# A change to a kernel

A Trainium2 kernel in raw Bass. Each change is traced through the code before it is run; then its result is given, and at the end why.

## The inputs

From the reference program:

~~~python
kernel_name = 'mk_prb_d1_jaxref_r8_f8fe02'
_drawn_inputs = setup_inputs
def setup_inputs(seed: int=0):
    np.random.seed(seed)
    _w = jnp.asarray
    def _L0_attn_setup():
        import jax, jax.numpy as jnp
        import numpy as np
        B, N, D = (2, 1024, 128)
        H = 16
        HD = D // H
        EPS = 1e-06
        def _feature_map(a):
            return jax.nn.elu(a) + 1.0
        key = jax.random.key(seed)
        ks = jax.random.split(key, 5)
        scale = 1.0 / np.sqrt(D)
        return {'x': jax.random.normal(ks[0], (B, N, D), dtype=jnp.float32), 'Wq': jax.random.normal(ks[1], (D, D), dtype=jnp.float32) * scale, 'Wk': jax.random.normal(ks[2], (D, D), dtype=jnp.float32) * scale, 'Wv': jax.random.normal(ks[3], (D, D), dtype=jnp.float32) * scale, 'Wo': jax.random.normal(ks[4], (D, D), dtype=jnp.float32) * scale}
    _L0_attn_in = _L0_attn_setup()
    def _L0_ffn_setup():
        import jax, jax.numpy as jnp
        import numpy as np
        E, D, F = (8, 128, 512)
        B, S = (4, 256)
        def _layernorm(x, g, b, eps=1e-05):
            mu = jnp.mean(x, axis=-1, keepdims=True)
            var = jnp.var(x, axis=-1, keepdims=True)
            return (x - mu) * jax.lax.rsqrt(var + eps) * g + b
        key = jax.random.key(seed)
        ks = jax.random.split(key, 5)
        return {'input_features': jax.random.normal(ks[0], (B, S, D), jnp.float32), 'centroids': jax.random.normal(ks[1], (E, D), jnp.float32) * 0.1, 'ln_g': jnp.ones((E, D), jnp.float32), 'ln_b': jnp.zeros((E, D), jnp.float32), 'w1': jax.random.normal(ks[2], (E, F, D), jnp.float32) * (1.0 / np.sqrt(D).astype(np.float32)), 'b1': jnp.zeros((E, F), jnp.float32), 'w2': jax.random.normal(ks[3], (E, D, F), jnp.float32) * (1.0 / np.sqrt(F).astype(np.float32)), 'b2': jnp.zeros((E, D), jnp.float32)}
    _L0_ffn_in = _L0_ffn_setup()
    _d = {'L0_attn_x': _L0_attn_in['x'], 'L0_attn_Wq': _L0_attn_in['Wq'], 'L0_attn_Wk': _L0_attn_in['Wk'], 'L0_attn_Wv': _L0_attn_in['Wv'], 'L0_attn_Wo': _L0_attn_in['Wo'], 'L0_ffn_centroids': _L0_ffn_in['centroids'], 'L0_ffn_ln_g': _L0_ffn_in['ln_g'], 'L0_ffn_ln_b': _L0_ffn_in['ln_b'], 'L0_ffn_w1': _L0_ffn_in['w1'], 'L0_ffn_b1': _L0_ffn_in['b1'], 'L0_ffn_w2': _L0_ffn_in['w2'], 'L0_ffn_b2': _L0_ffn_in['b2']}
    _x0 = _d['L0_attn_x']
    _d['L0_attn_x'] = jax.random.normal(jax.random.fold_in(jax.random.key(seed), 1), (16, 256, 128), dtype=_x0.dtype)
    del _x0
    return _d
def setup_inputs(seed=0):
    import zlib
    import numpy as np
    out = dict(_drawn_inputs(seed))
    spreads = {'L0_ffn_ln_g': (1.0, 0.2),
     'L0_ffn_ln_b': (0.0, 0.276),
     'L0_ffn_b1': (0.0, 0.284),
     'L0_ffn_b2': (0.0, 0.1)}
    factors = {'L0_attn_Wq': 7.135, 'L0_attn_Wk': 3.773}
    for name, (base, spread) in spreads.items():
        noise = np.random.default_rng([zlib.crc32(name.encode()), seed]).standard_normal(out[name].shape)
        drawn = base * np.exp(spread * noise) if base else spread * noise
        out[name] = jnp.asarray(drawn.astype(out[name].dtype))
    for name, factor in factors.items():
        out[name] = (out[name] * factor).astype(out[name].dtype)
    return out
~~~

## The kernel

This version passes the check below. Parts that the changes do not touch are left out, as marked.

~~~python
import concourse.bass as bass
from concourse import mybir
from contextlib import ExitStack
def linear_attention_and_routed_experts(
    nc, x_dram, wq_dram, wk_dram, wv_dram, wo_dram, cent_dram, g_dram, b_dram, w1_dram, b1_dram, w2_dram, b2_dram, out_dram,
):
    f32, bf16, f16, i32 = mybir.dt.float32, mybir.dt.bfloat16, mybir.dt.float16, mybir.dt.int32
    ALU = mybir.AluOpType
    ACT = mybir.ActivationFunctionType
    AX = mybir.AxisListType
    P = 128
    NB, NS, D = x_dram.shape
    NTOK = NB * NS
    NT = NTOK // P
    TB = NS // P
    _, FC, E = b1_dram.shape
    F = FC * P
    H = 16
    HD = D // H
    KVW = D + H
    NSTEP = NT + E - 1
    ZW = D + 4
    AT_C, AT_ALPHA = D, D + 1
    EPS_LN, EPS_ATT = 1e-5, 1e-6
    CHUNK = (0, 8, 20, 32)
    NCH = len(CHUNK) - 1
    TC = 12
    X_FIRST = 4
    TG = 4
    XN_POOL = 1
    CHOOSE = (0, 16, 28, 32)
    STORES = 4
    NG = NT // TG
    LAG = 1
    V_BANKS = 3
    K_BANKS = 4
    TOKENS_AT = 10
    KV_PER_BANK = 3
    AHEAD = 4
    W1_RING = 8
    PARTS = 4
    TH = NT // PARTS
    PER_WORD = 3
    TURN = 3
    LOOK = 3
    ZT_RING = 3
    FFN_AT = NB
    G_TWO = (2, 5, 8, 11, 14)
    S_TWO = (3, 6)
    PIECES = 8
    TP = NT // PIECES
    TO_TILES = 1.5 * P * 2.0 ** 23
    WORDS = NSTEP // PER_WORD
    assert D == P and TB == 2 and NSTEP == WORDS * PER_WORD and 8 * NT <= 256 and E == 8
    x_t = x_dram.rearrange("b (p j) d -> p b j d", p=P)
    out_t = out_dram.rearrange("b (p j) d -> p b j d", p=P)
    z_dram = nc.dram_tensor("z_rows", (NTOK, ZW), f32, kind="Internal").ap()
    z_t = z_dram.rearrange("(b p j) d -> p b j d", p=P, j=TB)
    out_rows = out_dram.rearrange("b n d -> (b n) d")
    ctx = ExitStack()
    with ctx:
        def sb(name, shape, dt=f32):
            return ctx.enter_context(nc.sbuf_tensor(name, shape, dt))
        def sem(name):
            return ctx.enter_context(nc.semaphore(name))
        bank = [ctx.enter_context(nc.psum_tensor(f"bank{i}", [P, 512], f32)) for i in range(8)]
        RANKS, TOKENS, KV = 7, 7, (5, 6, 4, 5, 6, 4)
        ZT, HT = 0, 5
        wq, wk, wo = (sb(n, [P, D]) for n in ("wq", "wk", "wo"))
        cent_wv = sb("cent_wv", [P, E + D])
        ln_g, ln_b = sb("ln_g", [P, E]), sb("ln_b", [P, E])
        w2 = sb("w2", [P, E * FC * D])
        b1 = sb("b1", [P, FC, E])
        b2 = sb("b2", [P, E * D])
        ident = sb("ident", [P, P])
        head_mask = sb("head_mask", [P, KVW])
        before = sb("before", [P, P], bf16)
        ones = sb("ones", [P, P], bf16)
        lane_neg = sb("lane_neg", [P, P, NT], f16)
        lane_row = sb("lane_row", [P, P], bf16)
        tile_start = sb("tile_start", [P, NT, NT], f16)
        start_row = sb("start_row", [P, NT], bf16)
        token_no = sb("token_no", [P, NT])
        token_half = sb("token_half", [P, NT], f16)
        rank_e = sb("rank_e", [P, E, NT])
        ones_f = sb("ones_f", [P, E * NT])
        reach = sb("reach", [P, NSTEP, E - 1])
        step_8 = sb("step_8", [1, NSTEP])
        step_pos = sb("step_pos", [P, NSTEP])
        place_in_word = sb("place_in_word", [1, PER_WORD])
        x = sb("x", [P, NT, D])
        xn = sb("xn", [P, NT, ZW])
        rows = sb("rows", [P, NT, ZW])
        xnT = sb("xnT", [P, NT * P])
        stats = sb("stats", [P, NT, 6])
        ms_a, ms_b = sb("ms_a", [P, 3, TC]), sb("ms_b", [P, TC])
        mean, var, var_half = (sb(n, [P, NT]) for n in ("mean", "var", "var_half"))
        log_var, rough = sb("log_var", [P, NT]), sb("rough", [P, NT])
        nw_a, nw_b = sb("nw_a", [P, TC]), sb("nw_b", [P, TC])
        rstd = sb("rstd", [P, NT])
        var_2, var_2_half, log_2, rough_2, sq_2, nw_2, rstd_2 = (
# ... lines 102 to 125 left out
        v_all = sb("v_all", [P, NT, E + KVW])
        feat_k = sb("feat_k", [P, NT, D])
        w1_now = feat_k
        kv_all = sb("kv_all", [P, NB, KVW])
        k_neg, k_exp = sb("k_neg", [P, 2, TB * P]), sb("k_exp", [P, K_BANKS, TB * P])
        q_neg, q_exp = k_neg, k_exp
        feat_q = sb("feat_q", [P, 2, TB * P])
        den, rden = sb("den", [P, TB, H]), sb("rden", [P, TB, H])
# ... lines 134 to 142 left out
        x_in = [sem(f"x_in{c}") for c in range(NCH)]
        cent_wv_in, small_in, bias_in, attw_in, w2_in = (sem(n) for n in ("cent_wv_in", "small_in", "bias_in", "attw_in", "w2_in"))
        w1_in = [sem(f"w1_in{i}") for i in range(W1_RING)]
        z_out = sem("z_out")
# ... lines 147 to 151 left out
            sem(n) for n in ("aug_ready", "rows_ready", "lane_full", "starts_full"))
        stat_done, chain, var_ready, log_ready, rough_ready = (sem(n) for n in ("stat_done", "chain", "var_ready", "log_ready", "rough_ready"))
        xn_by_dve, xn_by_pool, rstd_ready, eps_ready = sem("xn_by_dve"), sem("xn_by_pool"), sem("rstd_ready"), sem("eps_ready")
        var_2_ready, log_2_ready, rough_2_ready = sem("var_2_ready"), sem("log_2_ready"), sem("rough_2_ready")
        xt_done, xnT_ready = sem("xt_done"), sem("xnT_ready")
        route, max_ready, sig_exp, chosen_ready, meta_ready = (
            sem(n) for n in ("route", "max_ready", "sig_exp", "chosen_ready", "meta_ready"))
        ranks_done, tok_done, index_ready, expert_ready = (sem(n) for n in ("ranks_done", "tok_done", "index_ready", "expert_ready"))
        lane_ready, tile_val_ready, own_ready = sem("lane_ready"), sem("tile_val_ready"), sem("own_ready")
        v_done, v_copied = sem("v_done"), sem("v_copied")
        k_done, k_neg_ready, k_exp_ready, k_summed, kv_done, kv_ready = (
            sem(n) for n in ("k_done", "k_neg_ready", "k_exp_ready", "k_summed", "kv_done", "kv_ready"))
        q_done, q_neg_ready, q_exp_ready, q_ready = (sem(n) for n in ("q_done", "q_neg_ready", "q_exp_ready", "q_ready"))
        num_done, den_ready, rden_ready, heads_ready = (sem(n) for n in ("num_done", "den_ready", "rden_ready", "heads_ready"))
        ht_done, ht_copied, att_done, base_ready = (sem(n) for n in ("ht_done", "ht_copied", "att_done", "base_ready"))
        scaled_ready = sem("scaled_ready")
        turn_done, rowsT_ready, zt_ready, h_done, h_ready, y_done, y_own_ready, weight_ready, y_ready = (
            sem(n) for n in ("turn_done", "rowsT_ready", "zt_ready", "h_done", "h_ready", "y_done", "y_own_ready", "weight_ready", "y_ready"))
        block = ctx.enter_context(nc.Block(no_gpsimd_drain=True))
        def chunk_of(t):
            return [t < end for end in CHUNK[1:]].index(True)
        def wait_for(eng, s, n):
            if n > 0:
                eng.wait_ge(s, n)
        def hidden_bank(s):
            return 3 - s % 2
        def y_bank(s):
            return 7 - s % 2
        def q_bank(b):
            return bank[1 if b % 2 else 3]
        def num_bank(b):
            return bank[4 if b % 2 else 7]
        def out_bank(b):
            return bank[{NB - 3: 1, NB - 2: 4, NB - 1: 1}.get(b, 2 if b % 2 else 6)]
        def w1_place(s):
            return w1_now[:, s % W1_RING * FC:(s % W1_RING + 1) * FC, :]
        def one(v, i):
            return v[:, bass.ds(i, 1), 0:D].rearrange("p a d -> p (a d)")
        class Steps:
            def __init__(self, eng):
                self.eng, self.loaded = eng, {}
            def word(self, s):
                w = s // PER_WORD
                if w not in self.loaded:
                    self.loaded[w] = self.eng.value_load(word[0:1, w:w + 1], min_val=0, max_val=256 ** PER_WORD - 1)
                return self.loaded[w], 8 * (s % PER_WORD)
            def expert(self, s):
                v, at = self.word(s)
                return (v >> at) & 7 if at else v & 7
            def tile(self, s):
                v, at = self.word(s)
                return (v >> (at + 3)) & 31
        @block.sync
        def _(sp):
            def load_x(first_t, last_t):
                pairs = slice(first_t // TB, last_t // TB)
                return sp.dma_start(x[:, first_t:last_t, :].rearrange("p (b j) d -> p b j d", j=TB), x_t[:, pairs, :, :])
            load_x(0, X_FIRST).then_inc(x_first_in, 16)
            for c in range(NCH):
                load_x(X_FIRST if c == 0 else CHUNK[c], CHUNK[c + 1]).then_inc(x_in[c], 16)
            sp.dma_start(cent_wv[:, 0:E], cent_dram).then_inc(cent_wv_in, 16)
            sp.dma_start(cent_wv[:, E:E + D], wv_dram).then_inc(cent_wv_in, 16)
            for dst, src in ((wk, wk_dram), (wq, wq_dram), (wo, wo_dram)):
                sp.dma_start(dst[:, :], src).then_inc(attw_in, 16)
            for dst, src in ((ln_g, g_dram), (ln_b, b_dram)):
                sp.dma_start(dst[:, :], src).then_inc(small_in, 16)
            sp.dma_start(b1[:, :, :], b1_dram).then_inc(bias_in, 16)
            sp.dma_start(b2[:, :], b2_dram.rearrange("e d -> (e d)").partition_broadcast(P)).then_inc(bias_in, 16)
            sp.dma_start(w2[:, :], w2_dram).then_inc(w2_in, 16)
            sp.wait_ge(aug_ready, 2)
            sp.wait_ge(meta_ready, 2)
            sp.wait_ge(xn_by_pool, NG)
            sp.wait_ge(xn_by_dve, NG)
            for c in range(STORES):
                pairs = slice(c * NB // STORES, (c + 1) * NB // STORES)
                part = slice(c * NT // STORES, (c + 1) * NT // STORES)
                sp.dma_start(z_t[:, pairs, :, :], xn[:, part, :].rearrange("p (b j) d -> p b j d", j=TB)).then_inc(z_out, 16)
            def fetch_w1(s):
                e = steps.expert(s)
                wait_for(sp, h_done, s - W1_RING + 1)
                sp.dma_start(w1_place(s).rearrange("p c d -> p (c d)"), w1_dram[:, bass.ds(e * F, F)]).then_inc(w1_in[s % W1_RING], 16)
            def store_base(c):
                part = slice(c * TP, (c + 1) * TP)
                sp.wait_ge(base_ready, (c + 1) * TP // TB)
                sp.dma_start(out_t[:, c * TP // TB:(c + 1) * TP // TB, :, :],
                             x[:, part, :].rearrange("p (b j) d -> p b j d", j=TB)).then_inc(base_out, 16)
            sp.wait_ge(expert_ready, 1)
            sp.wait_ge(kv_done, NB)
# ... lines 240 to 249 left out
        def _(pool):
            g = nc.gpsimd
            fine = {"allow_small_or_imprecise_dtypes": True}
            g.iota(lane_row[:, :], pattern=[[-1, P]], base=0, channel_multiplier=0, **fine).then_inc(rows_ready, 1)
            g.iota(start_row[:, :], pattern=[[P, NT]], base=0, channel_multiplier=0, **fine).then_inc(rows_ready, 1)
# ... lines 255 to 284 left out
            g.memset(xn[:, :, AT_ALPHA + 1:ZW], 0.0).then_inc(aug_ready, 1)
            def normalise(gr):
                pool.wait_ge(rstd_ready, chunk_of(gr * TG) + 1)
                for t in range((gr + 1) * TG - XN_POOL, (gr + 1) * TG):
                    last = g.tensor_scalar(xn[:, t, 0:D], x[:, t, :], mean[:, t:t + 1], rstd[:, t:t + 1], ALU.subtract, ALU.mult)
                last.then_inc(xn_by_pool, 1)
            for gr in range(NG):
                normalise(gr)
            def gather(t):
                wait_for(pool, gather_in[t % AHEAD], 16 * (t // AHEAD))
                g.indirect_dma_start(
                    out=rows[:, t, :], out_offset=None, in_=z_dram,
                    in_offset=bass.IndirectOffsetOnAxis(ap=token_at[:, t:t + 1], axis=0),
                ).then_inc(gather_in[t % AHEAD], 16)
            def scatter_added(t):
                pool.wait_ge(y_ready, min(t + E, NSTEP))
                g.indirect_dma_start(
                    out=out_rows, out_offset=bass.IndirectOffsetOnAxis(ap=token_at[:, t:t + 1], axis=0),
                    in_=rows[:, t, 0:D], in_offset=None, compute_op=ALU.add,
                ).then_inc(y_out, 16)
            for b in range(NB):
                pool.wait_ge(k_exp_ready, b + 1)
                two = feat_k[:, TB * b:TB * (b + 1), :].rearrange("p j d -> p (j d)")
                g.tensor_tensor(two, two, k_exp[:, b % K_BANKS, :], ALU.add).then_inc(k_summed, 1)
            pool.wait_ge(z_out, 16 * STORES)
            pool.wait_ge(index_ready, 1)
# ... lines 311 to 317 left out
                    gather(next(gathers))
            for s in range(E):
                pool.wait_ge(h_done, s + 1)
                gather(next(gathers))
                if s in S_TWO:
                    pool.wait_ge(turn_done, s + LOOK + 2)
                    gather(next(gathers))
            pool.wait_ge(base_out, 16 * PIECES)
            for t in range(NT):
                scatter_added(t)
        @block.scalar
        def _(act):
            a = nc.scalar
            def rough_rstd(c):
                part = slice(CHUNK[c], CHUNK[c + 1])
                act.wait_ge(var_ready, c + 1)
                a.activation(log_var[:, part], var[:, part], ACT.Ln, bias=eps_ln[:, 0:1]).then_inc(log_ready, 1)
                act.wait_ge(log_ready, c + 1)
                a.activation(rough[:, part], log_var[:, part], ACT.Exp, scale=-0.5).then_inc(rough_ready, 1)
            def rough_rstd_2():
                act.wait_ge(var_2_ready, 1)
                a.activation(log_2[:, :], var_2[:, :], ACT.Ln).then_inc(log_2_ready, 1)
                act.wait_ge(log_2_ready, 1)
                a.activation(rough_2[:, :], log_2[:, :], ACT.Exp, scale=-0.5).then_inc(rough_2_ready, 1)
            def copy_xnT(gr):
                act.wait_ge(xt_done, gr + 1)
                a.activation(xnT[:, gr * TG * P:(gr + 1) * TG * P], bank[gr % 2][:, :], ACT.Copy).then_inc(xnT_ready, 1)
            def expand_lanes():
                act.wait_ge(rows_ready, 1)
                a.activation(lane_neg[:, :, :], lane_row[:, :].unsqueeze(2).to_broadcast([P, P, NT]), ACT.Copy).then_inc(lane_full, 1)
            def copy_v(b):
                act.wait_ge(v_done, b + 1)
                a.activation(v_all[:, TB * b:TB * (b + 1), 0:E + D],
                             bank[2 + b % V_BANKS][:, 0:TB * (E + D)].rearrange("p (j d) -> p j d", j=TB), ACT.Copy).then_inc(v_copied, 1)
            act.wait_ge(rows_ready, 1)
            a.activation(warm[:, :], lane_row[:, 0:1], ACT.Exp)
            expand_lanes()
            act.wait_ge(eps_ready, 1)
            rough_rstd(0)
            copy_xnT(0)
            copy_xnT(1)
            copy_v(0)
            copy_v(1)
            rough_rstd(1)
            for gr in range(2, NG + LAG):
                if gr < NG:
                    copy_xnT(gr)
                if gr == 3:
                    rough_rstd(2)
                for j in range(TG // TB):
                    copy_v((gr - LAG) * TG // TB + j)
                if gr == 6:
                    rough_rstd_2()
            act.wait_ge(max_ready, len(CHOOSE) - 1)
            a.activation(alpha_e[:, :], aff_max[:, :], ACT.Exp, scale=-1.0).then_inc(sig_exp, 1)
            def exp_of_k(b):
                part, neg = b % K_BANKS, b % 2
                act.wait_ge(k_done, b + 1)
                wait_for(act, k_summed, b - K_BANKS + 1)
                a.activation(k_neg[:, neg, :], bank[part][:, 0:TB * P], ACT.Relu, scale=-1.0).then_inc(k_neg_ready, 1)
                a.activation(feat_k[:, TB * b:TB * (b + 1), :].rearrange("p j d -> p (j d)"), bank[part][:, 0:TB * P], ACT.Relu)
                act.wait_ge(k_neg_ready, b + 1)
                a.activation(k_exp[:, part, :], k_neg[:, neg, :], ACT.Exp, scale=-1.0).then_inc(k_exp_ready, 1)
            for b in range(NB):
                exp_of_k(b)
            def exp_of_q(b, par):
                act.wait_ge(q_done, b + 1)
                wait_for(act, q_ready, b - 1)
                a.activation(q_neg[:, par, :], q_bank(b)[:, 0:TB * P], ACT.Relu, scale=-1.0).then_inc(q_neg_ready, 1)
                act.wait_ge(q_neg_ready, b + 1)
                a.activation(q_exp[:, par, :], q_neg[:, par, :], ACT.Exp, scale=-1.0).then_inc(q_exp_ready, 1)
            def copy_headsT(b, par):
                act.wait_ge(ht_done, b + 1)
                a.activation(headsT[:, par, :], bank[HT][:, 0:TB * P], ACT.Copy).then_inc(ht_copied, 1)
            def hidden(s, par, e):
                act.wait_ge(h_done, s + 1)
                for c in range(FC):
                    last = a.activation(hT[:, par, c * P:(c + 1) * P], bank[hidden_bank(s)][:, c * P:(c + 1) * P], ACT.Relu,
                                        bias=b1[:, c, bass.ds(e, 1)])
                last.then_inc(h_ready, 1)
            def copy_rowsT(t):
                act.wait_ge(turn_done, t + 1)
                a.activation(rowsT[:, t, 0:D], bank[ZT][:, 0:P], ACT.Copy).then_inc(rowsT_ready, 1)
            act.wait_ge(k_summed, NB - 2)
            act.wait_ge(bias_in, 16 * 2)
            act.wait_ge(expert_ready, 1)
            steps = Steps(act)
            steps.word(0)
            for j in range(FFN_AT + NSTEP):
                s = j - FFN_AT
                if j < NB:
                    exp_of_q(j, j % 2)
                if 0 <= s + LOOK < NT:
                    copy_rowsT(s + LOOK)
                if s >= 0:
                    hidden(s, s % 2, steps.expert(s))
                if 0 <= j - 2 < NB:
                    copy_headsT(j - 2, j % 2)
                if 0 <= s + 1 < NSTEP:
                    steps.word(s + 1)
        @block.tensor
        def _(pe):
            t_ = nc.tensor
            pe.wait_ge(ident_ready, 1)
            def transpose_x(gr):
                pe.wait_ge(xn_by_dve, gr + 1)
                pe.wait_ge(xn_by_pool, gr + 1)
                wait_for(pe, xnT_ready, gr - 1)
                for j in range(TG):
                    last = t_.transpose(bank[gr % 2][:, j * P:(j + 1) * P], xn[:, gr * TG + j, 0:D], ident[:, :])
                last.then_inc(xt_done, 1)
            def values(b):
                pe.wait_ge(xnT_ready, TB * b // TG + 1)
                wait_for(pe, v_copied, b - V_BANKS + 1)
                for j in range(TB):
                    t = TB * b + j
                    last = t_.matmul(bank[2 + b % V_BANKS][:, j * (E + D):(j + 1) * (E + D)], xnT[:, t * P:(t + 1) * P], cent_wv[:, :],
                                     start=True, stop=True)
                last.then_inc(v_done, 1)
            for gr in range(NG):
                transpose_x(gr)
                if gr == LAG:
                    pe.wait_ge(cent_wv_in, 16 * 2)
                for b in range((gr - LAG) * TG // TB, (gr - LAG + 1) * TG // TB):
                    if b >= 0:
                        values(b)
            for b in range((NG - LAG) * TG // TB, NB):
                values(b)
            def ranks():
                pe.wait_ge(const_ready, 6)
                pe.wait_ge(chosen_ready, 1)
                hot = chosen[:, :, :].rearrange("p e t -> p (e t)")
                t_.matmul(bank[RANKS][:, 0:E * NT], before[:, :], hot, start=True, stop=True)
                t_.matmul(bank[RANKS][:, E * NT:2 * E * NT], ones[:, :], hot, start=True, stop=True).then_inc(ranks_done, 1)
            def tokens():
                pe.wait_ge(tile_val_ready, 1)
                for t in range(NT):
                    if t % TH == 0:
                        pe.wait_ge(lane_ready, t // TH + 1)
                    last = t_.matmul(bank[TOKENS][:, 0:NT], lane_hot[:, :, t], tile_val[:, :, t],
                                     start=(t == 0), stop=(t == NT - 1))
                last.then_inc(tok_done, 1)
            def project_k(b):
                pe.wait_ge(xnT_ready, NG)
                wait_for(pe, k_exp_ready, b - K_BANKS + 1)
                if 2 <= b < K_BANKS:
                    pe.wait_ge(v_copied, NB)
                for j in range(TB):
                    t = TB * b + j
                    last = t_.matmul(bank[b % K_BANKS][:, j * P:(j + 1) * P], xnT[:, t * P:(t + 1) * P], wk[:, :], start=True, stop=True)
                last.then_inc(k_done, 1)
            def keys_values(b):
                pe.wait_ge(k_summed, b + 1)
                wait_for(pe, kv_ready, (b // KV_PER_BANK - len(KV) // 2 + 1) * KV_PER_BANK)
                at = b % KV_PER_BANK * KVW
                for j in range(TB):
                    last = t_.matmul(bank[KV[b // KV_PER_BANK]][:, at:at + KVW], feat_k[:, TB * b + j, :], v_all[:, TB * b + j, E:E + KVW],
                                     start=(j == 0), stop=(j == TB - 1))
                last.then_inc(kv_done, 1)
            def project_q(b):
                wait_for(pe, q_ready, b - 1)
                t_.matmul(q_bank(b)[:, 0:TB * P], wq[:, :], xnT[:, b * (TB * P):(b + 1) * (TB * P)], start=True, stop=True)\
                  .then_inc(q_done, 1)
            def num(b, par):
                pe.wait_ge(q_ready, b + 1)
                pe.wait_ge(kv_ready, NB)
                if b == 0:
                    pe.wait_ge(index_ready, 1)
                wait_for(pe, heads_ready, b - 1)
                for j in range(TB):
                    mm = t_.matmul(num_bank(b)[:, j * KVW:(j + 1) * KVW], feat_q[:, par, j * P:(j + 1) * P], kv_all[:, b, :],
                                   start=True, stop=True)
                mm.then_inc(num_done, 1)
            def turn_heads(b, par):
                pe.wait_ge(heads_ready, b + 1)
                wait_for(pe, ht_copied, b)
                for j in range(TB):
                    mm = t_.transpose(bank[HT][:, j * P:(j + 1) * P], heads[:, par, j, :], ident[:, :])
                mm.then_inc(ht_done, 1)
            def out_project(b, par):
                pe.wait_ge(ht_copied, b + 1)
                wait_for(pe, base_ready, b - 1)
                if b == NB - 2:
                    pe.wait_ge(heads_ready, NB)
                for j in range(TB):
                    mm = t_.matmul(out_bank(b)[:, j * D:(j + 1) * D], headsT[:, par, j * P:(j + 1) * P], wo[:, :],
                                   start=True, stop=True)
                mm.then_inc(att_done, 1)
            def turn_rows(t):
                pe.wait_ge(scaled_ready, t + 1)
                wait_for(pe, rowsT_ready, t)
                t_.transpose(bank[ZT][:, 0:P], scaled[:, t % TURN, :], ident[:, :]).then_inc(turn_done, 1)
            def hidden(s, par):
                pe.wait_ge(zt_ready, s + 1)
                pe.wait_ge(w1_in[s % W1_RING], 16 * (s // W1_RING + 1))
                if s == 1:
                    pe.wait_ge(base_ready, NB - 4)
                for c in range(FC):
                    last = t_.matmul(bank[hidden_bank(s)][:, c * P:(c + 1) * P], w1_now[:, s % W1_RING * FC + c, :], zT[:, s % ZT_RING, :],
                                     start=True, stop=True)
                last.then_inc(h_done, 1)
            def second(s, par, e):
                pe.wait_ge(h_ready, s + 1)
                wait_for(pe, y_own_ready, s - 1)
                if s == 0:
                    pe.wait_ge(heads_ready, NB - 1)
                if s == 1:
                    pe.wait_ge(base_ready, NB - 3)
                for c in range(FC):
                    last = t_.matmul(bank[y_bank(s)][:, 0:D], hT[:, par, c * P:(c + 1) * P],
                                     w2[:, bass.ds(e * (FC * D) + c * D, D)], start=(c == 0), stop=(c == FC - 1))
                last.then_inc(y_done, 1)
            pe.wait_ge(attw_in, 16 * 3)
            pe.wait_ge(aug_ready, 1)
            for b in range(K_BANKS):
                project_k(b)
            ranks()
            for b in range(NB - 1):
                if b + K_BANKS < NB:
                    project_k(b + K_BANKS)
                keys_values(b)
                if b == TOKENS_AT:
                    tokens()
            pe.wait_ge(k_exp_ready, NB)
            project_q(0)
            keys_values(NB - 1)
            pe.wait_ge(expert_ready, 1)
            steps = Steps(pe)
            steps.word(0)
            pe.wait_ge(w2_in, 16)
            for j in range(1, FFN_AT + NSTEP + 1):
                s = j - FFN_AT
                if j < NB:
                    project_q(j)
                if 0 <= s + LOOK < NT:
                    turn_rows(s + LOOK)
                if j - 1 < NB:
                    num(j - 1, (j - 1) % 2)
                if 0 <= s < NSTEP:
                    hidden(s, s % 2)
                if 0 <= j - 2 < NB:
                    turn_heads(j - 2, j % 2)
                if s >= 1:
                    second(s - 1, (s - 1) % 2, steps.expert(s - 1))
                if 0 <= j - 3 < NB:
                    out_project(j - 3, (j - 3) % 2)
        @block.vector
        def _(dve):
            v_ = nc.vector
            def statistics(c):
                if c < NCH:
                    dve.wait_ge(x_in[c] if c else x_first_in, 16)
                    for t in range(CHUNK[c], CHUNK[c + 1]):
                        if t == X_FIRST:
                            dve.wait_ge(x_in[c], 16)
                        ins = v_.bn_stats(stats[:, t, :], x[:, t, :])
                        if t == CHUNK[c + 1] - 1:
                            ins.then_inc(stat_done, 1)
                        yield
            chained = [0]
            def step(ins, filling):
                chained[0] += 1
                ins.then_inc(chain, 1)
                next(filling, None)
                dve.wait_ge(chain, chained[0])
            def moments(c, filling):
                part = slice(CHUNK[c], CHUNK[c + 1])
                n = CHUNK[c + 1] - CHUNK[c]
                st = stats[:, part, :]
                dve.wait_ge(stat_done, c + 1)
                v_.tensor_tensor(ms_a[:, 0, 0:n], st[:, :, 1], st[:, :, 4], ALU.add)
                v_.tensor_tensor(ms_a[:, 1, 0:n], st[:, :, 1], st[:, :, 4], ALU.subtract)
                step(v_.tensor_tensor(ms_a[:, 2, 0:n], st[:, :, 2], st[:, :, 5], ALU.add), filling)
                v_.tensor_scalar(mean[:, part], ms_a[:, 0, 0:n], 0.5, None, ALU.mult)
                step(v_.scalar_tensor_tensor(ms_b[:, 0:n], ms_a[:, 1, 0:n], 0.25, ms_a[:, 1, 0:n], ALU.mult, ALU.mult), filling)
                v_.scalar_tensor_tensor(var[:, part], ms_a[:, 2, 0:n], 1.0 / D, ms_b[:, 0:n], ALU.mult, ALU.add).then_inc(var_ready, 1)
            def rsqrts(c, filling):
                part = slice(CHUNK[c], CHUNK[c + 1])
                n = CHUNK[c + 1] - CHUNK[c]
                next(filling, None)
                next(filling, None)
                dve.wait_ge(var_ready, c + 1)
                v_.tensor_scalar(var_half[:, part], var[:, part], -0.5, -0.5 * EPS_LN, ALU.mult, ALU.add)
                next(filling, None)
                dve.wait_ge(rough_ready, c + 1)
                step(v_.tensor_tensor(nw_a[:, 0:n], rough[:, part], rough[:, part], ALU.mult), filling)
                step(v_.tensor_tensor(nw_b[:, 0:n], nw_a[:, 0:n], var_half[:, part], ALU.mult), filling)
                v_.scalar_tensor_tensor(rstd[:, part], nw_b[:, 0:n], 1.5, rough[:, part], ALU.add, ALU.mult).then_inc(rstd_ready, 1)
                next(filling, None)
                dve.wait_ge(rstd_ready, c + 1)
            def normalise(c):
                for t in range(CHUNK[c], CHUNK[c + 1]):
                    if t % TG < TG - XN_POOL:
                        ins = v_.tensor_scalar(xn[:, t, 0:D], x[:, t, :], mean[:, t:t + 1], rstd[:, t:t + 1], ALU.subtract, ALU.mult)
                        if t % TG == TG - XN_POOL - 1:
                            ins.then_inc(xn_by_dve, 1)
                        yield
            def finish(work):
                for _ in work:
                    pass
# ... lines 618 to 634 left out
            def second_norm():
                dve.wait_ge(var_2_ready, 1)
                v_.tensor_scalar(var_2_half[:, :], var_2[:, :], -0.5, None, ALU.mult)
                v_.scalar_tensor_tensor(spread[:, :], var[:, :], EPS_LN, rstd[:, :], ALU.add, ALU.mult)
                dve.wait_ge(rough_2_ready, 1)
                step(v_.tensor_tensor(sq_2[:, :], rough_2[:, :], rough_2[:, :], ALU.mult), nothing)
                step(v_.tensor_tensor(nw_2[:, :], sq_2[:, :], var_2_half[:, :], ALU.mult), nothing)
                step(v_.scalar_tensor_tensor(rstd_2[:, :], nw_2[:, :], 1.5, rough_2[:, :], ALU.add, ALU.mult), nothing)
                v_.tensor_tensor(xn[:, :, AT_C], spread[:, :], rstd_2[:, :], ALU.mult).then_inc(meta_ready, 1)
            steps_done = [0]
            def then(ins):
                steps_done[0] += 1
                ins.then_inc(route, 1)
                dve.wait_ge(route, steps_done[0])
            ahead = upto[:, 0:E * NT].rearrange("p (e t) -> p e t", e=E)
            rank_p = bank[RANKS][:, 0:E * NT].rearrange("p (e t) -> p e t", e=E)
            def choose(c):
                part = slice(CHOOSE[c], CHOOSE[c + 1])
                n = CHOOSE[c + 1] - CHOOSE[c]
                aff = v_all[:, part, 0:E]
                dve.wait_ge(v_copied, CHOOSE[c + 1] // TB)
                v_.tensor_reduce(aff_max[:, part], aff, AX.X, ALU.max).then_inc(max_ready, 1)
                dve.wait_ge(max_ready, c + 1)
                if c == 0:
                    dve.wait_ge(const_ready, 4)
                then(v_.tensor_tensor(rt_a[:, :, part], aff.rearrange("p t e -> p e t"),
                                      aff_max[:, part].unsqueeze(1).to_broadcast([P, E, n]), ALU.is_equal))
                then(v_.tensor_tensor(rt_b[:, :, part], rt_a[:, :, part], rank_e[:, :, part], ALU.mult))
                then(v_.tensor_reduce(first[:, part], rt_b[:, :, part].rearrange("p e t -> p t e"), AX.X, ALU.max))
                last = v_.tensor_tensor(chosen[:, :, part], rank_e[:, :, part], first[:, part].unsqueeze(1).to_broadcast([P, E, n]), ALU.is_equal)
                if c == len(CHOOSE) - 2:
                    last.then_inc(chosen_ready, 1)
            def weights():
                dve.wait_ge(sig_exp, 1)
                then(v_.tensor_scalar(alpha_1[:, :], alpha_e[:, :], 1.0, None, ALU.add))
                v_.reciprocal(xn[:, :, AT_ALPHA:AT_ALPHA + 1], alpha_1[:, :].unsqueeze(2)).then_inc(meta_ready, 1)
            def positions():
                dve.wait_ge(ranks_done, 1)
                total_p = bank[RANKS][:, E * NT:2 * E * NT]
                then(v_.tensor_tensor_scan(upto[:, 1:], ones_f[:, :], total_p, 0.0, ALU.mult, ALU.add))
                then(v_.tensor_tensor(rt_b[:, :, :], ahead, rank_p, ALU.add))
                then(v_.tensor_tensor(rt_a[:, :, :], rt_b[:, :, :], chosen[:, :, :], ALU.mult))
                then(v_.tensor_reduce(pos[:, :], rt_a[:, :, :].rearrange("p e t -> p t e"), AX.X, ALU.add))
                then(v_.tensor_scalar(pos_up[:, :], pos[:, :], -(P - 1) / 2.0, TO_TILES, ALU.add, ALU.add))
                v_.tensor_scalar(hi[:, :], pos_up[:, :], -TO_TILES, None, ALU.add)
                then(v_.scalar_tensor_tensor(lo_neg[:, :], pos_up[:, :], -TO_TILES, pos[:, :], ALU.add, ALU.subtract))
            def hot_tiles():
                dve.wait_ge(starts_full, 2)
                then(v_.tensor_tensor(tile_hot[:, :, :], tile_start[:, :, :], hi[:, :].unsqueeze(1).to_broadcast([P, NT, NT]), ALU.is_equal))
                v_.tensor_tensor(tile_val[:, :, :], tile_hot[:, :, :], token_half[:, :].unsqueeze(1).to_broadcast([P, NT, NT]), ALU.mult)\
                  .then_inc(tile_val_ready, 1)
            def hot_lanes(h):
                dve.wait_ge(lane_full, 1)
                part = slice(h * TH, (h + 1) * TH)
                v_.tensor_tensor(lane_hot[:, :, part], lane_neg[:, :, part], lo_neg[:, part].unsqueeze(1).to_broadcast([P, P, TH]),
                                 ALU.is_equal).then_inc(lane_ready, 1)
            def slot_tokens():
                dve.wait_ge(tok_done, 1)
                v_.tensor_scalar(token_at[:, :], bank[TOKENS][:, 0:NT], float(NTOK // 2), None, ALU.add).then_inc(index_ready, 1)
            def staircase():
                dve.wait_ge(const_ready, 14)
                then(v_.tensor_scalar(starts[:, :], upto[:, NT:(E - 1) * NT + 1:NT], float(NTOK - 1), None, ALU.min))
                then(v_.tensor_tensor(past[:, :, :], reach[:, :, :], starts[:, :].unsqueeze(1).to_broadcast([P, NSTEP, E - 1]), ALU.is_gt))
                v_.tensor_reduce(ex_f[:, :], past[:, :, :], AX.X, ALU.add).then_inc(own_ready, 1)
            def words():
                dve.wait_ge(own_ready, 1)
                then(v_.scalar_tensor_tensor(code[:, :], ex_f[0:1, :], -7.0, step_8[:, :], ALU.mult, ALU.add))
                then(v_.tensor_tensor(code_p[:, :].rearrange("p (w j) -> p w j", j=PER_WORD),
                                      code[:, :].rearrange("p (w j) -> p w j", j=PER_WORD),
                                      place_in_word[:, :].unsqueeze(1).to_broadcast([1, WORDS, PER_WORD]), ALU.mult))
                then(v_.tensor_reduce(word_f[:, :], code_p[:, :].rearrange("p (w j) -> p w j", j=PER_WORD), AX.X, ALU.add))
                v_.tensor_copy(word[:, :], word_f[:, :]).then_inc(expert_ready, 1)
            def owners():
                then(v_.scalar_tensor_tensor(row_pos[:, :], ex_f[:, :], -float(P), step_pos[:, :], ALU.mult, ALU.add))
                then(v_.tensor_tensor(past[:, :, :], row_pos[:, :].unsqueeze(2).to_broadcast([P, NSTEP, E - 1]),
                                      upto[:, NT:(E - 1) * NT + 1:NT].unsqueeze(1).to_broadcast([P, NSTEP, E - 1]), ALU.is_ge))
                then(v_.tensor_reduce(row_ex[:, :], past[:, :, :], AX.X, ALU.add))
                v_.tensor_tensor(own[:, :], row_ex[:, :], ex_f[:, :], ALU.is_equal).then_inc(own_ready, 1)
# ... lines 713 to 722 left out
            def mask_kv(g):
                some = slice(g * KV_PER_BANK, min((g + 1) * KV_PER_BANK, NB))
                n = some.stop - some.start
                dve.wait_ge(kv_done, some.stop)
                v_.tensor_tensor(kv_all[:, some, :], bank[KV[g]][:, 0:n * KVW].rearrange("p (b c) -> p b c", c=KVW),
                                 head_mask[:, :].unsqueeze(1).to_broadcast([P, n, KVW]), ALU.mult).then_inc(kv_ready, n)
            hot_lanes(0)
# ... lines 730 to 741 left out
            mask_kv(5)
            def scale(t):
                dve.wait_ge(gather_in[t % AHEAD], 16 * (t // AHEAD + 1))
                wait_for(dve, turn_done, t - TURN + 1)
                v_.tensor_scalar(scaled[:, t % TURN, :], rows[:, t, 0:D], rows[:, t, AT_C:AT_C + 1], None, ALU.mult).then_inc(scaled_ready, 1)
            def features_q(b, par):
                dve.wait_ge(q_exp_ready, b + 1)
                wait_for(dve, num_done, b - 1)
                v_.scalar_tensor_tensor(feat_q[:, par, :], q_bank(b)[:, 0:TB * P], 0.0, q_exp[:, par, :], ALU.max, ALU.add)\
                  .then_inc(q_ready, 1)
            def divide(b, par, between):
                dve.wait_ge(num_done, b + 1)
                nd = num_bank(b)[:, 0:TB * KVW].rearrange("p (j c) -> p j c", j=TB)
                v_.tensor_scalar(den[:, :, :], nd[:, :, D:KVW], EPS_ATT, None, ALU.add).then_inc(den_ready, 1)
                between()
                dve.wait_ge(den_ready, b + 1)
                v_.reciprocal(rden[:, :, :], den[:, :, :]).then_inc(rden_ready, 1)
                wait_for(dve, ht_done, b - 1)
                dve.wait_ge(rden_ready, b + 1)
                v_.tensor_tensor(heads[:, par, :, :].rearrange("p j (h m) -> p j h m", h=H),
                                 nd[:, :, 0:D].rearrange("p j (h m) -> p j h m", h=H),
                                 rden[:, :, :].unsqueeze(3).to_broadcast([P, TB, H, HD]), ALU.mult).then_inc(heads_ready, 1)
            def add_attention(b):
                dve.wait_ge(att_done, b + 1)
                two = x[:, b * TB:(b + 1) * TB, :]
                v_.tensor_tensor(two, out_bank(b)[:, 0:TB * D].rearrange("p (j d) -> p j d", j=TB), two, ALU.add).then_inc(base_ready, 1)
            def turned(s, e, tile):
                dve.wait_ge(rowsT_ready, min(s + 1, NT))
                wait_for(dve, h_done, s - ZT_RING + 1)
                v_.tensor_scalar(zT[:, s % ZT_RING, :], one(rowsT, tile), ln_g[:, bass.ds(e, 1)], ln_b[:, bass.ds(e, 1)],
                                 ALU.mult, ALU.add).then_inc(zt_ready, 1)
            def result(s, par, e, tile):
                dve.wait_ge(y_done, s + 1)
                v_.tensor_tensor(weight[:, par, :], own[:, s:s + 1], rows[:, bass.ds(tile, 1), AT_ALPHA:AT_ALPHA + 1].rearrange("p a d -> p (a d)"),
                                 ALU.mult).then_inc(weight_ready, 1)
                v_.tensor_tensor(y_own[:, par, :], bank[y_bank(s)][:, 0:D], b2[:, bass.ds(e * D, D)], ALU.add).then_inc(y_own_ready, 1)
            def accumulate(s, par, tile):
                dve.wait_ge(weight_ready, s + 1)
                dve.wait_ge(y_own_ready, s + 1)
                wait_for(dve, y_ready, s)
                v_.scalar_tensor_tensor(one(rows, tile), y_own[:, par, :], weight[:, par, :], one(rows, tile), ALU.mult, ALU.add)\
                  .then_inc(y_ready, 1)
            def nothing_between():
                pass
            def attention(j):
                q = (lambda: features_q(j, j % 2)) if j < NB else nothing_between
                if 0 <= j - 1 < NB:
                    divide(j - 1, (j - 1) % 2, q)
                else:
                    q()
            dve.wait_ge(small_in, 16 * 2)
# ... lines 793 to 796 left out
            for j in range(FFN_AT + NSTEP + 2):
                s = j - FFN_AT
                if s >= 2:
                    result(s - 2, s % 2, steps.expert(s - 2), steps.tile(s - 2))
                if -2 <= s < 0:
                    turned(s + 2, steps.expert(s + 2), steps.tile(s + 2))
                attention(j)
                if s >= 2:
                    accumulate(s - 2, s % 2, steps.tile(s - 2))
                if 2 <= s + 2 < NSTEP:
                    turned(s + 2, steps.expert(s + 2), steps.tile(s + 2))
                if 0 <= s + LOOK + 2 < NT:
                    scale(s + LOOK + 2)
                if 0 <= j - 3 < NB:
                    add_attention(j - 3)
                if 0 <= s + 3 < NSTEP:
                    steps.word(s + 3)
def kernel(L0_attn_x, L0_attn_Wq, L0_attn_Wk, L0_attn_Wv, L0_attn_Wo, L0_ffn_centroids, L0_ffn_ln_g, L0_ffn_ln_b,
# ... lines 815 to 818 left out
    P = 128
    x = np.ascontiguousarray(L0_attn_x)
    w1, b1, w2 = (np.asarray(v) for v in (L0_ffn_w1, L0_ffn_b1, L0_ffn_w2))
    E, F, D = w1.shape
    C = F // P
# ... lines 824 to 835 left out
    for name, a in laid.items():
        a = np.ascontiguousarray(a)
        arrays["in_" + name] = a
        args.append(nc.dram_tensor("in_" + name, a.shape, mybir.dt.from_np(a.dtype), kind="ExternalInput").ap())
    args.append(nc.dram_tensor("out", x.shape, mybir.dt.from_np(x.dtype), kind="ExternalOutput").ap())
    linear_attention_and_routed_experts(nc, *args)
    r = run_bass_kernel_spmd(nc, [arrays], core_ids=[0])
    return r.results[0]["out"]
~~~

## The check

Each version is built for the chip and then run in the instruction-level simulator with its race detector on. The run must end, and the outputs must be finite and agree with the reference within bounds. A version can fail by a data race, a semaphore race, a deadlock, NaN or inf, wrong values, a read of memory that it has not written, or a refusal by the build. The simulator fills memory that was never written with NaN and refuses most reads of bytes that still belong to an earlier tile. The race detector takes semaphore waits and drains, with what follows from them, as order. Queue order serves between TensorE's matmuls and transposes, except in the row-tile case below; on another engine it does not order a compute instruction's write after an earlier compute instruction's read, whatever the distance. It also counts as data races, when nothing orders them, two engines on one PSUM bank and 32-partition quadrant, reads included; two matmuls from different row tiles of one tiling mode into one bank and quadrant; and two Pool instructions in which different Q7 cores both read or both write the same 16 partitions, the cores being counted from each operand's start partition. A wait on an engine's compute instruction covers its earlier compute instructions. Most reads of SBUF or PSUM bytes last written under another tensor's name are refused, padding included.

## Change 1, to the kernel above

~~~diff
--- before.py
+++ after.py
@@ -34,6 +34,7 @@
     LAG = 1
     V_BANKS = 3
     K_BANKS = 4
+    K_FIRST = 4
     TOKENS_AT = 10
     KV_PER_BANK = 3
     AHEAD = 4
@@ -64,7 +65,7 @@
         def sem(name):
             return ctx.enter_context(nc.semaphore(name))
         bank = [ctx.enter_context(nc.psum_tensor(f"bank{i}", [P, 512], f32)) for i in range(8)]
-        RANKS, TOKENS, KV = 7, 7, (5, 6, 4, 5, 6, 4)
+        RANKS, TOKENS, KV = 7, 7, (4, 6, 5, 4, 6, 5)
         ZT, HT = 0, 5
         wq, wk, wo = (sb(n, [P, D]) for n in ("wq", "wk", "wo"))
         cent_wv = sb("cent_wv", [P, E + D])
@@ -183,6 +184,10 @@
             return bank[4 if b % 2 else 7]
         def out_bank(b):
             return bank[{NB - 3: 1, NB - 2: 4, NB - 1: 1}.get(b, 2 if b % 2 else 6)]
+        def k_psum(b):
+            if b < K_FIRST:
+                return bank[6 - b // 2][:, b % 2 * TB * P:(b % 2 + 1) * TB * P]
+            return bank[b % K_BANKS][:, 0:TB * P]
         def w1_place(s):
             return w1_now[:, s % W1_RING * FC:(s % W1_RING + 1) * FC, :]
         def one(v, i):
@@ -349,6 +354,14 @@
                 act.wait_ge(v_done, b + 1)
                 a.activation(v_all[:, TB * b:TB * (b + 1), 0:E + D],
                              bank[2 + b % V_BANKS][:, 0:TB * (E + D)].rearrange("p (j d) -> p j d", j=TB), ACT.Copy).then_inc(v_copied, 1)
+            def exp_of_k(b):
+                part, neg = b % K_BANKS, b % 2
+                act.wait_ge(k_done, b + 1 if b >= K_FIRST else b // 2 * 2 + 2)
+                wait_for(act, k_summed, b - K_BANKS + 1)
+                a.activation(k_neg[:, neg, :], k_psum(b), ACT.Relu, scale=-1.0).then_inc(k_neg_ready, 1)
+                a.activation(feat_k[:, TB * b:TB * (b + 1), :].rearrange("p j d -> p (j d)"), k_psum(b), ACT.Relu)
+                act.wait_ge(k_neg_ready, b + 1)
+                a.activation(k_exp[:, part, :], k_neg[:, neg, :], ACT.Exp, scale=-1.0).then_inc(k_exp_ready, 1)
             act.wait_ge(rows_ready, 1)
             a.activation(warm[:, :], lane_row[:, 0:1], ACT.Exp)
             expand_lanes()
@@ -356,29 +369,27 @@
             rough_rstd(0)
             copy_xnT(0)
             copy_xnT(1)
-            copy_v(0)
-            copy_v(1)
+            for b in range(K_FIRST):
+                copy_v(b)
             rough_rstd(1)
-            for gr in range(2, NG + LAG):
+            exp_of_k(0)
+            exp_of_k(1)
+            copy_xnT(2)
+            exp_of_k(2)
+            for gr in range(3, NG + LAG):
                 if gr < NG:
                     copy_xnT(gr)
                 if gr == 3:
                     rough_rstd(2)
                 for j in range(TG // TB):
                     copy_v((gr - LAG) * TG // TB + j)
+                if gr == 3:
+                    exp_of_k(3)
                 if gr == 6:
                     rough_rstd_2()
             act.wait_ge(max_ready, len(CHOOSE) - 1)
             a.activation(alpha_e[:, :], aff_max[:, :], ACT.Exp, scale=-1.0).then_inc(sig_exp, 1)
-            def exp_of_k(b):
-                part, neg = b % K_BANKS, b % 2
-                act.wait_ge(k_done, b + 1)
-                wait_for(act, k_summed, b - K_BANKS + 1)
-                a.activation(k_neg[:, neg, :], bank[part][:, 0:TB * P], ACT.Relu, scale=-1.0).then_inc(k_neg_ready, 1)
-                a.activation(feat_k[:, TB * b:TB * (b + 1), :].rearrange("p j d -> p (j d)"), bank[part][:, 0:TB * P], ACT.Relu)
-                act.wait_ge(k_neg_ready, b + 1)
-                a.activation(k_exp[:, part, :], k_neg[:, neg, :], ACT.Exp, scale=-1.0).then_inc(k_exp_ready, 1)
-            for b in range(NB):
+            for b in range(K_FIRST, NB):
                 exp_of_k(b)
             def exp_of_q(b, par):
                 act.wait_ge(q_done, b + 1)
@@ -434,10 +445,31 @@
                     last = t_.matmul(bank[2 + b % V_BANKS][:, j * (E + D):(j + 1) * (E + D)], xnT[:, t * P:(t + 1) * P], cent_wv[:, :],
                                      start=True, stop=True)
                 last.then_inc(v_done, 1)
+            def project_k(b):
+                pe.wait_ge(xnT_ready, TB * b // TG + 1)
+                if b == 0:
+                    pe.wait_ge(attw_in, 16 * 3)
+                if b == K_FIRST:
+                    pe.wait_ge(xnT_ready, NG)
+                if b == K_FIRST + 2:
+                    pe.wait_ge(v_copied, NB)
+                wait_for(pe, k_exp_ready, b - K_BANKS + 1 if b >= K_FIRST + K_BANKS else 0)
+                at = k_psum(b)
+                for j in range(TB):
+                    t = TB * b + j
+                    last = t_.matmul(at[:, j * P:(j + 1) * P], xnT[:, t * P:(t + 1) * P], wk[:, :], start=True, stop=True)
+                last.then_inc(k_done, 1)
             for gr in range(NG):
+                if gr == K_FIRST * TB // TG:
+                    for b in range(K_FIRST - TG // TB, K_FIRST):
+                        values(b)
+                    for b in range(K_FIRST):
+                        project_k(b)
                 transpose_x(gr)
                 if gr == LAG:
                     pe.wait_ge(cent_wv_in, 16 * 2)
+                if gr == K_FIRST * TB // TG:
+                    continue
                 for b in range((gr - LAG) * TG // TB, (gr - LAG + 1) * TG // TB):
                     if b >= 0:
                         values(b)
@@ -457,18 +489,11 @@
                     last = t_.matmul(bank[TOKENS][:, 0:NT], lane_hot[:, :, t], tile_val[:, :, t],
                                      start=(t == 0), stop=(t == NT - 1))
                 last.then_inc(tok_done, 1)
-            def project_k(b):
-                pe.wait_ge(xnT_ready, NG)
-                wait_for(pe, k_exp_ready, b - K_BANKS + 1)
-                if 2 <= b < K_BANKS:
-                    pe.wait_ge(v_copied, NB)
-                for j in range(TB):
-                    t = TB * b + j
-                    last = t_.matmul(bank[b % K_BANKS][:, j * P:(j + 1) * P], xnT[:, t * P:(t + 1) * P], wk[:, :], start=True, stop=True)
-                last.then_inc(k_done, 1)
             def keys_values(b):
                 pe.wait_ge(k_summed, b + 1)
                 wait_for(pe, kv_ready, (b // KV_PER_BANK - len(KV) // 2 + 1) * KV_PER_BANK)
+                if b == 0:
+                    pe.wait_ge(v_copied, NB)
                 at = b % KV_PER_BANK * KVW
                 for j in range(TB):
                     last = t_.matmul(bank[KV[b // KV_PER_BANK]][:, at:at + KVW], feat_k[:, TB * b + j, :], v_all[:, TB * b + j, E:E + KVW],
@@ -527,13 +552,12 @@
                     last = t_.matmul(bank[y_bank(s)][:, 0:D], hT[:, par, c * P:(c + 1) * P],
                                      w2[:, bass.ds(e * (FC * D) + c * D, D)], start=(c == 0), stop=(c == FC - 1))
                 last.then_inc(y_done, 1)
-            pe.wait_ge(attw_in, 16 * 3)
             pe.wait_ge(aug_ready, 1)
-            for b in range(K_BANKS):
+            for b in range(K_FIRST, K_FIRST + K_BANKS):
                 project_k(b)
             ranks()
             for b in range(NB - 1):
-                if b + K_BANKS < NB:
+                if b >= K_FIRST and b + K_BANKS < NB:
                     project_k(b + K_BANKS)
                 keys_values(b)
                 if b == TOKENS_AT:
~~~

### Trace

1. Hunks in order.
- `K_FIRST = 4`: new constant.
- `KV` becomes (4, 6, 5, 4, 6, 5): banks of `keys_values` and `mask_kv`.
- `k_psum(b)`: b=0,1 use bank 6, columns 0:256 and 256:512; b=2,3 use bank 5 likewise; b≥4 use `bank[b % 4]`.
- `exp_of_k` moves up, reads `k_psum`, waits `k_done` ≥ 2,2,4,4 for b<4.
- ScalarE order changes: `copy_v(0..3)` early, `exp_of_k(0..3)` among the copies; the late loop starts at 4.
- `project_k` moves up with new waits on `xnT_ready`, `attw_in`, `v_copied`, `k_exp_ready`; at gr=2 TensorE issues `values(2,3)`, `project_k(0..3)`, then `transpose_x(2)`.
- Old `project_k` removed; `keys_values(0)` waits `v_copied` ≥ 16.
- Top-level `attw_in` wait removed; projections 4..7 precede `ranks()`, 8..15 sit in the loop for b=4..11.

2. New orders, with NB=16, NG=8, TG//TB=2.
TensorE: T0, T1, wait `cent_wv_in`, V0, V1, V2, V3, K0..K3, T2, T3, V4, V5, T4, V6, V7, ..., T7, V12, V13, V14, V15, K4..K7, ranks, KV0..KV3, K8, KV4, ...
ScalarE: rstd0, X0, X1, cv0..cv3, rstd1, E0, E1, X2, E2, X3, rstd2, cv4, cv5, E3, X4, cv6, cv7, ..., X7, cv12, cv13, cv14, cv15 (gr=8), alpha, E4..E15.
Each of 16 values, copies, projections and exps occurs once, in ascending order, so the counts `v_done`, `v_copied`, `k_done`, `k_exp_ready` keep their meaning.

3. Can the early part deadlock? V2, V3 need `xnT_ready` ≥ 2 (X1); V3 needs `v_copied` ≥ 1. K0..K3 need `xnT_ready` 1,1,2,2 and `attw_in` 48, which the sync queue issues without waits. rstd1 waits `var_ready` 2 after cv3; cv3 depends on groups 0 and 1 (tiles 0..7, chunk 0) only. E0..E3 have `wait_for(act, k_summed, b - 3)` with n ≤ 0, so none. X2 needs T2, which needs chunk 1 normalised, which needs rstd1, already issued. X3 needs T3, group 3 being tiles 12..15, chunk 1. rstd2 keeps its place after X3. T3 waits `xnT_ready` 2, T4 waits 3. V4 waits `v_copied` 2, V6 waits 4. No cycle appears in the printed lines. The VectorE call order (lines 618 to 634, 713 to 722, 730 to 741) is left out.

4. Banks 6 and 5 in the early part. Does E0 read bank 6 while K1 writes its other half? The Trainium skill (PSUM — Partial Sum Buffer) states that different columns of one bank and quadrant still collide. `act.wait_ge(k_done, ... b // 2 * 2 + 2)` gives 2 for b=0,1 and 4 for b=2,3, so both projections of the bank are complete. All matmuls are `start=True, stop=True`; clearing the bits leaves the neighbours' data. Neither bank has an earlier user. Operands are PSUM slices read by ScalarE and written by TensorE, both legal.

5. `k_neg[:, neg, :]` reuse. E2 rewrites slot 0, read by the Exp of E0. Between them E1 does `act.wait_ge(k_neg_ready, 2)`, met by E1's first Relu, which follows E0's Exp on ScalarE and so covers it. E3 is covered by E2's wait, E4 by E3's. `k_exp[:, 0, :]` in E4 waits `k_summed` ≥ 1. `feat_k` writes are covered by `k_exp_ready`, which Pool awaits; Pool reaches that loop after its `normalise` calls, and nothing before alpha waits on `k_summed`.

6. K4..K7 lose the `k_exp_ready` wait, their banks 0..3 not having held keys. Banks 0 and 1 were last read by X6 and X7: `if b == K_FIRST: pe.wait_ge(xnT_ready, NG)` covers K4 and K5. Bank 2 was last read by cv15 (2+15%3=2), bank 3 by cv13: K6 waits `v_copied` ≥ 16, and K7 follows it. K8 (bank 0) waits `k_exp_ready` ≥ 5, the Exp of E4, issued after both PSUM reads of E4. K15 waits 12, E11 on bank 3. All four banks are ordered.

7. KV banks, first use. KV0..KV2 write bank 4, last read by cv14 (2+14%3=4); `v_copied` ≥ 16 is awaited in K6 and again in `keys_values(0)`, which also orders the reads of `v_all`. KV3..KV5 write bank 6, read by E0 and E1: KV3 waits `k_summed` ≥ 4, whose Pool add waited `k_exp_ready` ≥ 4, after E3. KV6..KV8 write bank 5, read by E2 and E3, covered by the same chain. Second use: KV9 waits `kv_ready` ≥ (3−3+1)·3 = 3 for bank 4, KV12 waits 6 for bank 6, KV15 waits 9 for bank 5. These match `mask_kv(0..2)` under the new tuple.

8. Progress in the key loop. KV4 needs `k_summed` 5, from E4, after alpha, which waits `max_ready` 3 and so `v_copied` 16. `ranks()` waits `chosen_ready`, independent of KV. K8 before KV4 waits on E4, needing `k_done` 5, already issued. `wq` and `wo` stay behind `attw_in` through K0. `aug_ready` still precedes KV0.

9. Later users of banks 4, 5, 6 against the last masks. Now `mask_kv(3)` reads bank 4, `mask_kv(4)` bank 6, `mask_kv(5)` bank 5, and KV15 writes bank 5. `num(0)` does `pe.wait_ge(kv_ready, NB)`, so every TensorE instruction after it follows all masks. Before it stand `project_q(0)` on `q_bank(0)` = bank 3, KV15, and `project_q(1)` on bank 1; `turn_rows` needs s+3 ≥ 0, so j ≥ 13, and uses bank 0. `turn_heads` (bank 5), `num_bank` 4, `out_bank` 6 and 4, `y_bank` 6 all come after `num(0)`. `project_q(0)` follows `pe.wait_ge(k_exp_ready, NB)`, which frees banks 3 and 1. KV15 on bank 5 can overlap `mask_kv(4)` on bank 6 and `mask_kv(3)` on bank 4, different banks. Does `mask_kv(g)` read a bank still being written? It waits `kv_done` ≥ 3, 6, ..., 15, 16, the end of its group.

10. Aliases and semaphores. `w1_now = feat_k`: `fetch_w1` stays behind `kv_done` ≥ 16. `q_neg`, `q_exp` alias the key buffers; for `q_exp` the wait is `act.wait_ge(k_summed, NB - 2)`: slots 0 and 1 of `k_exp` were last read by Pool for b=12,13, count 14. `kv_ready` rises by 3, and the waits 3, 6, 9, 16 land on its steps. `attw_in` is awaited at the full 48. `xnT_ready` waits 3 and 4 in K4..K7 are subsumed by the wait for 8. `k_done` has one incrementing engine, and the Trainium skill (TensorE: Matmul & The Clock Gate) states that matmuls finish in program order, so counts 2 and 4 name K1 and K3. Bank 7 (`ranks`, `tokens`) is untouched; SBUF does not grow.

11. Weighing. No race, cycle or unwritten read follows from the printed lines, and the arithmetic is unchanged. The riskiest new access is ScalarE reading half of bank 6 or 5 beside the projection into the other half, closed by the `k_done` wait of `b // 2 * 2 + 2`; next is KV3 reusing bank 6, closed by `pe.wait_ge(k_summed, b + 1)`. The remaining doubt is the omitted VectorE ordering. The version is expected to pass.

Verdict before the run: it passes the check (chance of passing: 88 in 100).

### Result

The version passed the check. It also gave the right result on a Trainium2 chip.

## Why change 1 passed

A near version failed with a data race:

~~~text
PsumBankConflict: PSUM bank conflict (core 0): Activation READ(bank6) and the earlier PE WRITE(bank6) both use PSUM bank 6, partitions 0-31, and nothing orders them: the earlier instruction is PE instruction #20 and engine Activation is only synchronized with PE instructions through #18.
Prior Instruction I-2609 :  PE Matmult out=[dt.float32@bank6_set+384:[[512, 128], [1, 128]]] in=[dt.float32@wk_set:[[128, 128], [1, 128]], dt.float32@xnT_set+384:[[4096, 128], [1, 128]]] start_tensor_calc=True stop_tensor_calc=True tile_size=(128, 128) tile_position=(0, 0)  update:S[k_done]++1
[cut]
~~~

From that version to this one:

~~~diff
--- before.py
+++ after.py
@@ -357,5 +357,5 @@
             def exp_of_k(b):
                 part, neg = b % K_BANKS, b % 2
-                act.wait_ge(k_done, b + 1)
+                act.wait_ge(k_done, b + 1 if b >= K_FIRST else b // 2 * 2 + 2)
                 wait_for(act, k_summed, b - K_BANKS + 1)
                 a.activation(k_neg[:, neg, :], k_psum(b), ACT.Relu, scale=-1.0).then_inc(k_neg_ready, 1)
~~~

The tightest place is `k_psum(b)` for b < `K_FIRST`: two projections share one PSUM bank, b=0 and b=1 in columns 0:256 and 256:512 of bank 6, b=2 and b=3 likewise in bank 5. The Trainium skill (PSUM — Partial Sum Buffer) states that two engines on one bank and quadrant collide even at disjoint columns, and the check counts that as a race.

The line that keeps it right is `act.wait_ge(k_done, b + 1 if b >= K_FIRST else b // 2 * 2 + 2)`. It gives 2, 2, 4, 4 for b = 0..3, so ScalarE reads a bank only after both projections into it are complete.

The near version waited `k_done` ≥ `b + 1`, which is 1 for b=0. The message shows PE instruction #20, I-2609, writing `bank6_set+384` from `xnT_set+384` with `update:S[k_done]++1`: the j=1 matmul of `project_k(1)`, at column 256+128 = 384, tile t=3. ScalarE was synchronized only through #18, the end of `project_k(0)`. The reader is not named; it is likely the first Relu of `exp_of_k(0)`. In the earlier kernel each projection had `bank[b % K_BANKS]` to itself, so `b + 1` sufficed. For b=2 on bank 5 the gap does not open: `copy_xnT(2)` stands before `exp_of_k(2)` and waits `xt_done` ≥ 3, and `transpose_x(2)` follows `project_k(3)` on TensorE, so that wait already covers both projections into bank 5.

The trace in hindsight. Step 4 decided it: it computed the `k_done` waits 2, 2, 4, 4 and tied them to the bank-and-quadrant rule, and step 11 named that access as the riskiest. Step 10 has one slip: `kv_ready` does not always rise by 3, since `mask_kv(5)` covers b=15 alone and adds 1, from 15 to 16; the waits 3, 6, 9 and 16 still land on its steps. Step 3 rested on the left-out VectorE call order for its claim that no cycle forms, and step 9 on the left-out placing of `mask_kv(0..4)`. The pass settles both for the simulated run, and the chip run gave the right result.

To carry over. When a change packs two matmul outputs into one PSUM bank and quadrant, and nothing orders the second matmul after the read of the first half, check that the ScalarE or VectorE reader of either half is ordered after the last matmul into that bank, by its completion count or by a wait that already covers it, not only after its own half.
